# A change to a kernel

A Trainium2 kernel in raw Bass. Each change is traced through the code before it is run; then its result is given, and at the end why.

## The inputs

The reference program's inputs, by name, type and shape:

~~~text
x: float32 [128, 64, 128]
ctx_768: float32 [128, 64, 96]
g_xattn: float32 [2]
g_ffn: float32 [2]
L0_xattn_Wq: float32 [128, 512]
L0_xattn_Wk: float32 [96, 512]
L0_xattn_Wv: float32 [96, 512]
L0_xattn_Wo: float32 [512, 128]
L0_xattn_bo: float32 [128]
L0_ffn_gate_query: float32 [16, 128]
L0_ffn_log_temp: float32 []
L0_ffn_w1: float32 [16, 128, 512]
L0_ffn_b1: float32 [16, 512]
L0_ffn_w2: float32 [16, 512, 128]
L0_ffn_b2: float32 [16, 128]
L1_xattn_Wq: float32 [128, 1024]
L1_xattn_Wk: float32 [96, 1024]
L1_xattn_Wv: float32 [96, 1024]
L1_xattn_Wo: float32 [1024, 128]
L1_xattn_bo: float32 [128]
L1_ffn_Wr: float32 [128, 8]
L1_ffn_br: float32 [8]
L1_ffn_W1: float32 [8, 128, 128]
L1_ffn_b1: float32 [8, 128]
L1_ffn_W2: float32 [8, 128, 128]
L1_ffn_b2: float32 [8, 128]
~~~

## The kernel

This version passes the check below. Parts that the changes do not touch are left out, as marked.

~~~python
from contextlib import ExitStack
import concourse.bass as bass
from concourse import mybir
F32 = mybir.dt.float32
F16 = mybir.dt.float16
U32 = mybir.dt.uint32
I32 = mybir.dt.int32
ALU = mybir.AluOpType
ACT = mybir.ActivationFunctionType
AX = mybir.AxisListType
P = 128
B, N, D, DC = 128, 64, 128, 96
NT = B * N // P
DH = 64
NE, CAP, DFF = 16, 32, 512
FT = DFF // P
ITERS = 6
# ... lines 18 to 20 left out
    def __init__(self, reg, mult, off):
        self.reg, self.mult, self.off = reg, mult, off
# ... lines 23 to 26 left out
    def div(self, g):
        return Step(self.reg, self.mult // g, self.off // g)
    def mod(self, m):
        assert self.reg is None or self.mult % m == 0
        return self.off % m
    def inside(self, n):
        return True if self.reg is not None else 0 <= self.off < n
    def upto(self, n):
        return self if self.reg is not None or self.off <= n else Step(None, 0, n)
    def times(self, k, add=0):
        if self.reg is None:
            return self.off * k + add
        return self.reg * (self.mult * k) + (self.off * k + add)
# ... lines 40 to 43 left out
    def __init__(self, handle, start):
        self.handle, self.start = handle, start
def wait(eng, sem, step, per=1, add=0):
    if isinstance(sem, Counter):
        sem, add = sem.handle, add + sem.start
    if step.reg is None and step.times(per, per + add) <= 0:
        return
    eng.wait_ge(sem, step.times(per, per + add))
# ... lines 52 to 66 left out
def _build(nc, whole, I, out):
    made = {}
    def sb(ctx, name, shape, dt):
        made[name] = made.get(name, 0) + 1
        return ctx.enter_context(nc.sbuf_tensor(f"{name}_{made[name]}", shape, dt))
    def ps(ctx, name, shape, dt):
        made[name] = made.get(name, 0) + 1
        return ctx.enter_context(nc.psum_tensor(f"{name}_{made[name]}", shape, dt))
    def sem(name):
        return nc.alloc_semaphore(name=name)
    class Sems:
        def __init__(self, stage):
            self.stage, self.all = stage, {}
# ... lines 80 to 87 left out
        for to, frm in pairs:
# ... lines 89 to 91 left out
    ident16 = sb(whole, "ident16", [P, P], F16)
    ident32 = sb(whole, "ident32", [P, P], F32)
# ... lines 94 to 97 left out
    zero_col = sb(whole, "zero_col", [P, 1], F32)
    gates = sb(whole, "gates", [P, 4], F32)
    tanh_g = sb(whole, "tanh_g", [P, 4], F32)
    half_g = sb(whole, "half_g", [P, 1], F32)
    stats = sb(whole, "stats", [P, NT, 6], F32)
    mean = sb(whole, "mean", [P, NT], F32)
    rstd = sb(whole, "rstd", [P, NT], F32)
# ... lines 105 to 117 left out
        def _(e):
            n = load_all(e, S0["gates"], [(gates[:, 0:2], I["g_xattn"].partition_broadcast(P)),
                                        (gates[:, 2:4], I["g_ffn"].partition_broadcast(P))])
            e.wait_ge(S0["gates"], n)
            e.wait_ge(S0["zero"], 1)
            e.activation(tanh_g[:], gates[:], ACT.Tanh, bias=zero_col[:]).then_inc(S0["tanh"], 1)
            e.wait_ge(S0["tanh"], 1)
            e.activation(half_g[:], tanh_g[:, 3:4], ACT.Copy, scale=1.0 / TOPK)
        @block.vector
        def _(e):
            e.memset(zero_col[:], 0.0).then_inc(S0["zero"], 1)
            e.memset(eps_col[:], EPS)
            for q in range(4):
                e.memset(block_of_p[32 * q:32 * q + 32, :], float(N * (q % 2)))
            e.wait_ge(S0["iota"], 1)
            e.tensor_scalar(token_of_p[64:P, :], token_of_p[64:P, :], -float(N), None, ALU.add)
# ... lines 134 to 150 left out
            e_dve.tensor_tensor(lo, raw, hi, ALU.subtract).then_inc(s["w_lo"], 1)
# ... lines 152 to 154 left out
    def matmul3(e, to, left, right, start=True, stop=True, **flags):
        three = products((left, right))
        for n, (a, b) in enumerate(three):
            last = e.matmul(to, a, b, start=start and n == 0, stop=stop and n == 2, **flags)
        return last
    def queue_norm_vector(e, s, lnt):
# ... lines 161 to 172 left out
    def queue_norm_scalar(e, s, lnt):
        e.wait_ge(s["v"], 5)
        e.activation(lnt[:, 2, :], lnt[:, 1, :], ACT.Sqrt, bias=eps_col[:], scale=1.0 / D).then_inc(s["sqrt"], 1)
# ... lines 176 to 186 left out
    def norm_statistics(tag):
        s = Sems(tag)
        with ExitStack() as c:
            lnt = sb(c, "lnt", [P, 3, NT], F32)
            with nc.Block() as block:
                @block.vector
                def _(e):
                    queue_norm_vector(e, s, lnt)
                @block.scalar
                def _(e):
                    queue_norm_scalar(e, s, lnt)
        s.close()
    def fold_weights(s, G, raw, wqT, wkT, wvT, AT, Bw, psW, psA, psB):
# ... lines 200 to 232 left out
        def scalar(e):
            for g in range(G):
# ... lines 235 to 237 left out
                e.activation(wqT[:], psW[:, 0], ACT.Copy).then_inc(s["wT_scalar"], 1)
                e.activation(wkT[:], psW[:, 1, :, 0:DC], ACT.Copy).then_inc(s["wT_scalar"], 1)
                for n, (frm, to) in enumerate(parts(g, 0)):
                    e.wait_ge(s["fold"], 2 * g + n + 1)
                    e.activation(to, frm, ACT.Copy).then_inc(s["fold_hi"], 1)
        def vector(e):
            for g in range(G):
                e.wait_ge(s["wT"], g + 1)
                if g:
                    e.wait_ge(s["fold"], 2 * g)
                e.tensor_copy(wvT[:], psW[:, 2, :, 0:DC]).then_inc(s["wT_vector"], 1)
                for n, ((frm, to), (_, hi)) in enumerate(zip(parts(g, 1), parts(g, 0))):
# ... lines 250 to 256 stand in the diff
        with ExitStack() as c:
            AT = sb(c, "AT", [DC, 2, G, 8, D], F16)
            Bw = sb(c, "Bw", [DC, 2, G, 2, 4, D], F16)
            bo_rep = sb(c, "bo_rep", [P, D], F32)
# ... lines 261 to 266 stand in the diff
                wqT = sb(cw, "wqT", [P, 4, P], F32)
                wkT = sb(cw, "wkT", [P, 4, DC], F32)
                wvT = sb(cw, "wvT", [P, 4, DC], F32)
# ... lines 270 to 275 stand in the diff
                fold_tensor, fold_scalar, fold_vector = fold_weights(
                    s, G, (raw[:, 0, :], raw[0:DC, 1, :], raw[0:DC, 2, :], raw_o),
                    wqT, wkT, wvT, AT, Bw, psW, psA, psB)
                with nc.Block() as block:
                    @block.sync
                    def _(e):
                        load_all(e, s["w"], weights + [(bo_rep[:], bo.partition_broadcast(P))])
                        if first:
# ... lines 284 to 291 stand in the diff
                    @block.scalar
                    def _(e):
                        if not first:
                            queue_norm_scalar(e, s, lnt)
                        fold_scalar(e)
                        if first:
                            queue_norm_scalar(e, s, lnt)
                    @block.vector
                    def _(e):
# ... lines 301 to 308 left out
                        e.wait_ge(s["rstd"], 1)
                        e.scalar_tensor_tensor(nmr[:], mean[:], -1.0, rstd[:], ALU.mult, ALU.mult)
            cT = sb(c, "cT", [DC, 2, 2, P], F16)
            xn = sb(c, "xna", [P, 2, D], F32)
            xT = sb(c, "xTa", [P, 2, P], F32)
# ... lines 314 to 329 left out
            psX = psXC[:, 0:P]
# ... lines 331 to 333 left out
            class Unit:
                def __init__(self, j, k):
                    self.j = j - k
                    self.on = self.j.inside(U)
                    self.par = self.j.mod(2)
                    self.g = self.j.mod(2 * G) % G
                    self.t, self.tp = self.j.div(G), (self.j.mod(2 * G) // G) % 2
                    self.opens, self.closes = self.on and self.g == 0, self.on and self.g == G - 1
            def ring(t, tp):
                return (t - tp).div(2)
            with nc.Block() as block:
                @block.sync
# ... lines 346 to 351 stand in the diff
                            wait(e, s["ct"], a.t)
                            e.dma_start(context_T[bass.ds(a.t.value, 1)].rearrange("o p k -> p (o k)"),
                                        cT[:, a.tp].rearrange("p h t -> p (h t)")).then_inc(s[f"stored{a.tp}"], 16)
                        else:
                            wait(e, s["Vb"], a.j - G - 1)
# ... lines 357 to 363 stand in the diff
                @block.tensor
                def _(e):
                    def body(j):
# ... lines 367 to 375 left out
                        def keys(a, b):
# ... lines 377 to 381 left out
                            last.then_inc(s[f"U{b}"], 1)
                        if a.opens:
                            wait(e, s["ln"], a.t)
                            wait(e, s["ct" if first else "xt"], a.t - 1)
                            e.transpose(psX, xn[:, a.tp, :], ident32[:]).then_inc(s["X"], 1)
# ... lines 387 to 438 left out
                def _(e):
                    def body(j):
# ... lines 441 to 449 left out
                        if a.opens:
                            wait(e, s["X"], a.t - 2)
                            e.activation(xn[:, a.tp, :], tile_of(a.t, x), ACT.Identity, bias=column_of(a.t, nmr),
                                         scale=column_of(a.t, rstd)).then_inc(s["ln"], 1)
# ... lines 454 to 465 left out
                        if first and a.on:
# ... lines 467 to 469 left out
                            e.activation(cT[:, a.tp], psC, ACT.Copy).then_inc(s["ct"], 1)
# ... lines 471 to 476 left out
                        if a.on:
                            wait(e, s["S"], a.j - 2)
                            for b in range(2):
                                wait(e, s[f"U{b}"], a.j)
                                e.activation(u[:, a.par, 4 * b:4 * b + 4].rearrange("p h l -> p (h l)"),
                                             psU[:, b, :], ACT.Copy).then_inc(s[f"uc{b}"], 1)
                    pipeline(e, body, 0, U + 2, 4, U, 4)
                @block.gpsimd
                def _(e):
                    def body(j):
# ... lines 487 to 497 left out
                        if a.opens:
                            wait(e, s["ln"], a.t)
                            e.tensor_tensor(tile_of(a.t, x), tile_of(a.t, x), bo_rep[:], ALU.add).then_inc(s["bo"], 1)
                        if a1.on:
                            wait(e, s["rden"], a1.j)
# ... lines 503 to 508 stand in the diff
                    def body(j):
                        a, a1, a2, a3 = (Unit(j, k) for k in range(4))
                        def value_lo(a, b, name):
                            wait(e, s["vh" + name], a.j)
                            e.tensor_tensor(vB[:, a.par, 1, b].rearrange("p k d -> p (k d)"), psV[:, b, :],
                                            vB[:, a.par, 0, b].rearrange("p k d -> p (k d)"), ALU.subtract)\
                             .then_inc(s["vl" + name], 1)
                        if a1.on:
                            wait(e, s["exp"], a1.j)
                            wait(e, s["mul"], a1.j - 2)
                            e.tensor_reduce(den[:, a1.par, :], E[:, a1.par], AX.X, ALU.add).then_inc(s["den"], 1)
                            wait(e, s["den"], a1.j)
                            e.reciprocal(rden[:, a1.par, :], den[:, a1.par, :]).then_inc(s["rden"], 1)
# ... lines 522 to 526 left out
                        if a.on:
                            wait(e, s["S"], a.j)
                            e.tensor_reduce(top[:], psS[:], AX.X, ALU.max).then_inc(s["max"], 1)
                            wait(e, s["max"], a.j)
                            wait(e, s["plo"], a.j - 2)
                            e.tensor_tensor(E[:, a.par], psS[:], top[:].unsqueeze(2).broadcast_to([P, 8, N]),
                                            ALU.subtract).then_inc(s["sub"], 1)
# ... lines 534 to 536 left out
                        if a1.on:
                            value_lo(a1, 0, "a")
                        if a2.closes:
                            wait(e, s["PV"], a2.j)
                            wait(e, s["bo"], a2.t)
                            e.scalar_tensor_tensor(tile_of(a2.t, x), psY[:, 0:D], gate, tile_of(a2.t, x),
# ... lines 543 to 758 stand in the diff
                            chosen = k0 * ROUNDS + 4 * r
                            taken = k0 * (ROUNDS - 1) + 4 * r
                            left = [lg[:, k0 + k, :] if r == 0 else row[:, k, :] for k in range(4)]
# ... lines 762 to 781 left out
                def _(e):
                    for k in range(NE):
                        e.wait_ge(s["idx"], k // 4 + 1)
                        for q in range(4):
                            e.matmul(psG[32 * q:32 * q + 32, k, :], vals[:, k, :], ident32[:, q::4],
                                     start=True, stop=True)
                            last = e.matmul(psI[32 * q:32 * q + 32, k, :], idx32[:, k, :], ident32[:, q::4],
# ... lines 789 to 796 stand in the diff
        ROWS = GB * CAP
        RT = ROWS // P
        NG = B // GB
        with ExitStack() as c:
            ones = sb(c, "ones", [64, P], F16)
            xnf = sb(c, "xnfe", [P, 2, D], F32)
            xn = sb(c, "xne", [P, 2, 2, D], F16)
# ... lines 804 to 817 left out
                def _(e):
                    for n in seeded.values():
                        e.sem_inc(n.handle, n.start)
                @block.vector
                def _(e):
                    e.memset(ones[:], 1.0)
            def flat(G, per, i, mult, off):
                reg = 0 if isinstance(G, int) else G * per
                if isinstance(G, int):
                    off += G * per
                if i is not None:
                    reg = reg + i * mult
                return Step(None, 0, off) if isinstance(reg, int) else Step(reg, 1, off)
            class At:
                def __init__(self, G, e, i=None):
                    self.G, self.e, self.i = G, e, i
                    self.par = e % 2
                    self.fixed = isinstance(G, int)
                    self.j = flat(G, NE, i, 4, e)
                    self.k, self.bp = (e + 1) // 2, (e + 1) % 2
                    self.t = flat(G, GT, i, 2, GT + self.k)
# ... lines 839 to 872 left out
            with nc.Block() as block:
                @block.tensor
                def _(e):
# ... lines 876 to 893 left out
                    def body(a):
# ... lines 895 to 952 left out
                def _(e):
# ... lines 954 to 964 left out
                    def body(a):
# ... lines 966 to 980 left out
                        for ft in range(FT):
                            if ft == 2:
                                others()
                            if a.has(1):
# ... lines 985 to 987 left out
                                e.activation(g32[:, ft, :], psH[:, ft, :], ACT.Gelu_apprx_tanh,
                                             bias=b1T[:, bass.ds(a.expert(1) * FT + ft, 1)]).then_inc(s["gelu"], 1)
# ... lines 990 to 996 left out
                def _(e):
# ... lines 998 to 1063 left out
                    def residual(G):
                        wait(e, seeded["A"], At(G, NE - 1).j)
                        for q in range(2):
                            xs = x[:].rearrange("p (t h) d -> p t h d", h=2)[:, bass.ds(G * RT, RT), q, :]
                            last = e.scalar_tensor_tensor(xs, psA[:, q], gate, xs, ALU.mult, ALU.add)
# ... lines 1069 to 1074 left out
    def routed(tag, so):
        norm_statistics(tag + "n")
        s = Sems(tag)
        with ExitStack() as c:
# ... lines 1079 to 1122 left out
                    def _(e):
                        e.iota(i8[:], [[1, NE1]], base=0, channel_multiplier=0,
                               allow_small_or_imprecise_dtypes=True).then_inc(s["i8"], 1)
# ... lines 1126 to 1128 left out
                    def _(e):
                        e.wait_ge(s["var"], 1)
                        e.activation(sd[:, 0:1], mv[:, 1:2], ACT.Sqrt, bias=eps_col[:]).then_inc(s["sd"], 1)
                        e.wait_ge(s["c"], 64)
                        split(e, None, s, 0, *parts[0])
                        e.wait_ge(s["ln0"], 1)
                        split(e, None, s, 1, *parts[1])
                        e.wait_ge(s["w"], 32)
                        split(e, None, s, 2, *parts[2])
                        split(e, None, s, 3, *parts[3])
# ... lines 1139 to 1195 left out
            TS = 2
            BK = 2 * TS * TOPK
            STEPS = NT // TS
            xnf = sb(c, "xnfr", [P, 2, TS, D], F32)
            xn = sb(c, "xnr", [P, 2, 2, TS, D], F16)
            xT = sb(c, "xTr", [P, 2, 2, TS * P], F16)
# ... lines 1202 to 1205 left out
            psX = ps(c, "psXr", [P, 2, TS, P], F16)
# ... lines 1207 to 1210 left out
            with nc.Block() as block:
                @block.tensor
                def _(e):
# ... lines 1214 to 1218 left out
                    def body(j):
# ... lines 1220 to 1259 left out
                def _(e):
                    def body(j):
# ... lines 1262 to 1276 left out
                def _(e):
                    def body(j):
# ... lines 1279 to 1289 left out
                        if (j + 2).inside(STEPS):
                            par = (j + 2).mod(2)
                            wait(e, s["x_hi"], j + 2)
                            e.tensor_tensor(xn[:, par, 1], xnf[:, par], xn[:, par, 0], ALU.subtract)\
                             .then_inc(s["x_lo"], 1)
                        if (j + 1).inside(STEPS):
                            wait(e, s["X"], j + 1)
                            e.tensor_copy(xT[:, (j + 1).mod(2)], psX[:].rearrange("p h k t -> p h (k t)"))\
                             .then_inc(s["xT"], 1)
                        if j.inside(STEPS):
                            wait(e, s["H"], j)
                            wait(e, s["gelu"], j - 1)
                            bias = b1s[:, bass.ds(j.times(2 * TS), 2 * TS), :].rearrange("p b k -> p (b k)")
                            e.tensor_tensor(a32[:], psH[:, j.mod(2)], bias.unsqueeze(2).broadcast_to([P, BK, N]),
                                            ALU.add).then_inc(s["bias"], 1)
                        if (j - 3).inside(STEPS):
# ... lines 1306 to 1308 left out
                            e.scalar_tensor_tensor(xs, psZ[:, t.mod(2), 0:TS, :], half_g[:], xs,
                                                   ALU.mult, ALU.add).then_inc(s["res"], 1)
                        if (j + 3).inside(STEPS):
                            par = (j + 3).mod(2)
                            wait(e, s["x_lo"], j + 1)
# ... lines 1314 to 1317 left out
                            last.then_inc(s["ln"], 1)
                    pipeline(e, body, -3, STEPS + 3, 6, STEPS - 4, 2)
                @block.sync
                def _(e):
                    for k in range(0, NT, 8):
                        e.wait_ge(s["res"], (k + 8) // TS)
                        e.dma_start(ov[:, k:k + 8, :], x[:, k:k + 8, :]).then_inc(so, 16)
# ... lines 1325 to 1333 stand in the diff
_OUTS = [((B, N, D), "float32")]
def kernel(**inputs):
    import numpy as _np
# ... lines 1337 to 1347 left out
    shape, dtype = _OUTS[0]
# ... lines 1349 to 1352 left out
~~~

## The check

Each version is built for the chip and then run in the instruction-level simulator with its race detector on. The run must end, and the outputs must be finite and agree with the reference within bounds. A version can fail by a data race, a semaphore race, a deadlock, NaN or inf, wrong values, a read of memory that it has not written, or a refusal by the build. The simulator fills memory that was never written with NaN and refuses most reads of bytes that still belong to an earlier tile.

## Change 1, to the kernel above

~~~diff
--- before.py
+++ after.py
@@ -250,7 +250,8 @@
                     e.wait_ge(s["fold_hi"], 2 * g + n + 1)
                     e.tensor_tensor(to, frm, hi, ALU.subtract).then_inc(s["fold_lo"], 1)
         return tensor, scalar, vector
-    def attention(tag, G, Wq, Wk, Wv, Wo, bo, gate, first=False):
+    def attention(tag, G, Wq, Wk, Wv, Wo, bo, gate, ew=None):
+        first = ew is not None
         U = NT * G
         INNER = 512 * G
         s = Sems(tag)
@@ -261,6 +262,16 @@
             nmr = sb(c, "nmr", [P, NT], F32)
             if first:
                 ctx32 = sb(c, "ctx32", [P, NT, DC], F32)
+                rawe = sb(c, "rawe", [P, 2, DFF], F32)
+                w1v = I["L0_ffn_w1"].rearrange("e d f -> d e f")
+                w2v = I["L0_ffn_w2"].rearrange("e (k p) d -> p e k d", p=P)
+                def load_w1(e, n):
+                    e.dma_start(rawe[:, 0], w1v[:, bass.ds(n.value, 1), :].rearrange("d e f -> d (e f)"))\
+                     .then_inc(s["ew1"], 16)
+                def load_w2(e, n):
+                    e.dma_start(rawe[:, 1].rearrange("p (k d) -> p k d", d=D),
+                                w2v[:, bass.ds(n.value, 1)].rearrange("p e k d -> p (e k) d"))\
+                     .then_inc(s["ew2"], 16)
             with ExitStack() as cw:
                 lnt = sb(cw, "lnt", [P, 3, NT], F32)
                 raw = sb(cw, "raw", [P, 4, INNER], F32)
@@ -270,6 +281,9 @@
                 psW = ps(cw, "psW", [P, 3, 4, P], F32)
                 psA = ps(cw, "psA", [P, 2, 512], F32)
                 psB = ps(cw, "psB", [P, 2, 512], F32)
+                if first:
+                    raw_b2 = sb(cw, "raw_b2", [64, NE * D], F32)
+                    hi_b2 = sb(cw, "hi_b2", [64, NE * D], F16)
                 raw_o = raw[:, 3, :].rearrange("p (k d) -> p k d", d=D)
                 weights = [(raw[:, 0, :], Wq), (raw[0:DC, 1, :], Wk), (raw[0:DC, 2, :], Wv),
                            (raw_o, Wo.rearrange("(k p) d -> p k d", p=P))]
@@ -284,8 +298,33 @@
                             load_x(e, s)
                             for t in range(0, NT, 16):
                                 e.dma_start(ctx32[:, t:t + 16, :], cv[:, t:t + 16, :]).then_inc(s[f"c{t}"], 16)
+                            with nc.allow_non_contiguous_dma("a small bias, transposed once"):
+                                e.dma_start(ew.b1T[:], I["L0_ffn_b1"].rearrange("e (k p) -> p (e k)", p=P))\
+                                 .then_inc(s["b1"], 16)
+                            e.dma_start(ew.gq[:], I["L0_ffn_gate_query"]).then_inc(s["gq"], 16)
+                            e.dma_start(ew.temp[:, 0:1], I["L0_ffn_log_temp"].partition_broadcast(P))\
+                             .then_inc(s["temp"], 16)
+                            e.wait_ge(s["b2_zero"], 2)
+                            for r in (0, 32):
+                                e.dma_start(raw_b2[r:r + 1, :], I["L0_ffn_b2"].rearrange("e d -> (e d)").unsqueeze(0))\
+                                 .then_inc(s["b2"], 16)
                             for t in range(0, NT, 16):
                                 e.wait_ge(s[f"c{t}"], 16)
+                            for name in ("b1", "gq", "temp"):
+                                e.wait_ge(s[name], 16)
+                    @block.gpsimd
+                    def _(e):
+                        if first:
+                            b2_flat = ew.b2[:].rearrange("p e d -> p (e d)")
+                            e.memset(raw_b2[:], 0.0).then_inc(s["b2_zero"], 1)
+                            e.memset(b2_flat, 0.0).then_inc(s["b2_zero"], 1)
+                            e.wait_ge(s["b2_zero"], 2)
+                            e.wait_ge(s["b2"], 32)
+                            e.tensor_copy(hi_b2[:], raw_b2[:]).then_inc(s["b2_hi"], 1)
+                            e.wait_ge(s["b2_hi"], 1)
+                            e.tensor_copy(b2_flat[0:1], hi_b2[0:1]).then_inc(s["b2_pair"], 1)
+                            e.wait_ge(s["b2_pair"], 1)
+                            e.tensor_tensor(b2_flat[32:33], raw_b2[32:33], hi_b2[32:33], ALU.subtract)
                     @block.tensor
                     def _(e):
                         fold_tensor(e)
@@ -346,6 +385,16 @@
                 def _(e):
                     def body(j):
                         a = Unit(j, 0)
+                        if first and a.par == 0:
+                            turn = a.j.mod(4)
+                            if turn == 0:
+                                n = a.j.div(4)
+                                wait(e, s["ew_lo"], n, 2, -1)
+                                load_w2(e, n)
+                            elif (a.j + 2).inside(U):
+                                n = (a.j - 2).div(4) + 1
+                                wait(e, s["ew_lo"], n, 2, -2)
+                                load_w1(e, n)
                         if not a.opens:
                             return
                         if first:
@@ -357,7 +406,9 @@
                             e.dma_start(cT[:, a.tp].rearrange("p h t -> p (h t)"),
                                         context_T[bass.ds(a.t.value, 1)].rearrange("o p k -> p (o k)"))\
                              .then_inc(s[f"ctx{a.tp}"], 16)
-                    pipeline(e, body, 0, U, 4, U, 4)
+                    if first:
+                        load_w1(e, Step(None, 0, 0))
+                    pipeline(e, body, 0, U, 4, U - 4, 4)
                     if first:
                         for tp in range(2):
                             e.wait_ge(s[f"stored{tp}"], 16 * NT // 2)
@@ -503,6 +554,17 @@
                             e.tensor_tensor(E[:, a1.par], E[:, a1.par],
                                             rden[:, a1.par, :].unsqueeze(2).broadcast_to([P, 8, N]), ALU.mult)\
                              .then_inc(s["mul"], 1)
+                        if first and a.on:
+                            turn = a.j.mod(4)
+                            n = (a.j - turn).div(4)
+                            w = ew.w1 if turn < 2 else ew.w2.rearrange("p h e k d -> p h e (k d)")
+                            hi, lo = (w[:, hl, bass.ds(n.value, 1), :].rearrange("p e f -> p (e f)") for hl in range(2))
+                            if turn % 2 == 0:
+                                wait(e, s["ew1" if turn == 0 else "ew2"], n, 16)
+                                e.tensor_copy(hi, rawe[:, turn // 2]).then_inc(s["ew_hi"], 1)
+                            else:
+                                wait(e, s["ew_hi"], n, 2, turn // 2 - 1)
+                                e.tensor_tensor(lo, rawe[:, turn // 2], hi, ALU.subtract).then_inc(s["ew_lo"], 1)
                     pipeline(e, body, 0, U + 2, 4, U, 4)
                 @block.vector
                 def _(e):
@@ -543,216 +605,215 @@
                                                    ALU.mult, ALU.add).then_inc(s["res"], 1)
                     pipeline(e, body, 0, U + 3, 4, U, 4)
         s.close()
-    def expert_choice(tag, gate):
-        norm_statistics(tag + "n")
+    class ExpertWeights:
+        def __init__(self, c):
+            self.w1 = sb(c, "ew1", [P, 2, NE, DFF], F16)
+            self.w2 = sb(c, "ew2", [P, 2, NE, FT, D], F16)
+            self.b1T = sb(c, "eb1T", [P, NE * FT], F32)
+            self.b2 = sb(c, "eb2", [64, NE, D], F16)
+            self.gq = sb(c, "gq32", [NE, D], F32)
+            self.temp = sb(c, "temp", [P, 3], F32)
+    def expert_choice(tag, gate, ew):
         with ExitStack() as c:
-            w1 = sb(c, "ew1", [P, 2, NE, DFF], F16)
-            w2 = sb(c, "ew2", [P, 2, NE, FT, D], F16)
             idx16 = sb(c, "idx16", [P, NE * CAP], F16)
             gate_slot = sb(c, "gate_slot", [P, NE, 32], F32)
             tok_slot = sb(c, "tok_slot", [P, NE, 32], F32)
-            b1T = sb(c, "eb1T", [P, NE * FT], F32)
-            b2 = sb(c, "eb2", [64, NE, D], F16)
-            select_tokens(tag + "s", w1, w2, idx16, gate_slot, tok_slot, b1T, b2)
-            run_experts(tag + "e", gate, w1, w2, idx16, gate_slot, tok_slot, b1T, b2)
-    def select_tokens(tag, w1, w2, idx16, gate_slot, tok_slot, b1T, b2):
+            select_tokens(tag + "s", ew, idx16, gate_slot, tok_slot)
+            run_experts(tag + "e", gate, ew, idx16, gate_slot, tok_slot)
+    def select_tokens(tag, ew, idx16, gate_slot, tok_slot):
         s = Sems(tag)
+        temp = ew.temp
         with ExitStack() as c:
             lg = sb(c, "lg", [P, NE, N], F32)
+            rs = sb(c, "rs", [P, N], F32)
+            lg_dram = nc.dram_tensor("gate_logits", [B, NE, N], F32).ap()
+            rs_dram = nc.dram_tensor("token_scale", [NT, P], F32).ap()
             with ExitStack() as cl:
-                gq32 = sb(cl, "gq32", [P, NE], F32)
-                gq = sb(cl, "gq", [P, 2, NE], F16)
                 LT = 4
                 STEPS = NT // LT
-                xnf = sb(cl, "xnf", [P, 2, LT, D], F32)
-                xn = sb(cl, "xn", [P, 2, 2, LT, D], F16)
-                xT = sb(cl, "xTs", [P, 2, 2, LT * P], F16)
-                L = sb(cl, "L", [NE, NT * P], F32)
+                lnt = sb(cl, "lnt", [P, 3, NT], F32)
+                rsT = sb(cl, "rsT", [NT, P], F32)
+                gsum = sb(cl, "gsum", [NE, 2], F32)
+                gqc = sb(cl, "gqc", [NE, D], F32)
+                gq = sb(cl, "gq", [P, 2, NE], F16)
+                xh = sb(cl, "xh", [P, 2, 2, LT, D], F16)
+                xT = sb(cl, "xTs", [P, 2, 2, LT, P], F16)
+                L = sb(cl, "L", [P, 2, P], F32)
                 psX = ps(cl, "psXs", [P, 2, 2, LT, P], F16)
-                psL = ps(cl, "psL", [NE, 2, LT * P], F32)
+                psL = ps(cl, "psL", [P, 2, 512], F32)
+                psG = ps(cl, "psG", [P, 512], F32)
                 with nc.Block() as block:
                     @block.sync
                     def _(e):
-                        with nc.allow_non_contiguous_dma("a small weight, transposed once"):
-                            e.dma_start(gq32[:], I["L0_ffn_gate_query"].rearrange("e d -> d e")).then_inc(s["gq"], 16)
-                        wait(e, s["l"], Step(None, 0, STEPS - 1))
-                        for k in range(NE):
-                            e.dma_start(lg[:, k, :], L[k:k + 1].rearrange("e (b n) -> e b n", n=N))\
-                             .then_inc(s["lg"], 16)
-                        e.wait_ge(s["lg"], 16 * NE)
+                        e.wait_ge(s["rsT"], 1)
+                        e.dma_start(rs_dram, rsT[:]).then_inc(s["rs_out"], 16)
+                        e.wait_ge(s["rs_out"], 16)
+                        e.dma_start(rs[:], rs_dram.rearrange("t (b n) -> (t b) n", n=N)).then_inc(s["rs"], 16)
+                        for j in range(STEPS):
+                            e.wait_ge(s["l"], j + 1)
+                            for k in range(LT):
+                                t = LT * j + k
+                                e.dma_start(lg_dram[2 * t:2 * t + 2].rearrange("b e n -> e b n"),
+                                            L[32 * k:32 * k + NE, j % 2, :].rearrange("e (b n) -> e b n", n=N))\
+                                 .then_inc(s[f"lg_out{j % 2}"], 16)
+                        for par in range(2):
+                            e.wait_ge(s[f"lg_out{par}"], 16 * LT * STEPS // 2)
+                        e.dma_start(lg[:], lg_dram).then_inc(s["lg"], 16)
+                        e.wait_ge(s["lg"], 16)
+                        e.wait_ge(s["rs"], 16)
                     @block.tensor
                     def _(e):
-                        def body(j):
-                            if (j + 1).inside(STEPS):
-                                par = (j + 1).mod(2)
-                                wait(e, s["x_lo"], j + 1)
-                                wait(e, s["xT"], j - 1)
-                                for hl in range(2):
-                                    for k in range(LT):
-                                        last = e.transpose(psX[:, par, hl, k, :], xn[:, par, hl, k, :], ident16[:])
-                                last.then_inc(s["X"], 1)
-                            if j.inside(STEPS):
-                                par = j.mod(2)
-                                if j.reg is None:
-                                    wait(e, s["gq_lo"], Step(None, 0, 0))
-                                wait(e, s["xT"], j)
-                                wait(e, s["l"], j - 2)
-                                matmul3(e, psL[:, par], (gq[:, 0, :], gq[:, 1, :]),
-                                        (xT[:, par, 0, :], xT[:, par, 1, :])).then_inc(s["L"], 1)
-                        pipeline(e, body, -1, STEPS, 2, STEPS - 2, 2)
+                        def logits(j):
+                            par = j % 2
+                            e.wait_ge(s["xT"], j + 1)
+                            if j >= 2:
+                                e.wait_ge(s["l"], j - 1)
+                            for n, (gl, xl) in enumerate(((0, 0), (0, 1), (1, 0))):
+                                for k in range(LT):
+                                    last = e.matmul(psL[32 * k:32 * k + NE, par, 0:P], gq[:, gl, :], xT[:, par, xl, k, :],
+                                                    start=n == 0, stop=n == 2)
+                            last.then_inc(s["L"], 1)
+                        e.wait_ge(s["gqc"], 1)
+                        e.transpose(psG[:, 0:NE], gqc[:], ident32[0:NE, 0:NE]).then_inc(s["gqT"], 1)
+                        for j in range(STEPS):
+                            par = j % 2
+                            e.wait_ge(s["x_lo"], j + 1)
+                            if j >= 2:
+                                e.wait_ge(s["xT"], j - 1)
+                            for hl in range(2):
+                                for k in range(LT):
+                                    last = e.transpose(psX[:, par, hl, k, :], xh[:, par, hl, k, :], ident16[:])
+                            last.then_inc(s["X"], 1)
+                            if j == 0:
+                                e.wait_ge(s["gq_lo"], 1)
+                            if j == 2:
+                                e.wait_ge(s["rstd"], 1)
+                                e.wait_ge(s["gq_lo"], 1)
+                                e.transpose(psG[0:NT, P:2 * P], rstd[:], ident32[:]).then_inc(s["rT"], 1)
+                            if j >= 1:
+                                logits(j - 1)
+                        logits(STEPS - 1)
                     @block.scalar
                     def _(e):
-                        e.wait_ge(s["gq"], 16)
-                        e.activation(gq[:, 0, :], gq32[:], ACT.Copy).then_inc(s["gq_hi"], 1)
-                        def body(j):
-                            if (j + 2).inside(STEPS):
-                                par = (j + 2).mod(2)
-                                wait(e, s["ln"], j + 2)
-                                wait(e, s["X"], j)
-                                e.activation(xn[:, par, 0], xnf[:, par], ACT.Copy).then_inc(s["x_hi"], 1)
-                            if j.inside(STEPS):
-                                wait(e, s["L"], j)
-                                e.activation(L[:, bass.ds(j.times(LT * P), LT * P)], psL[:, j.mod(2)], ACT.Copy)\
-                                 .then_inc(s["l"], 1)
-                        pipeline(e, body, -2, STEPS, 2, STEPS - 2, 2)
+                        def hi(j):
+                            if j >= 2:
+                                e.wait_ge(s["X"], j - 1)
+                            e.activation(xh[:, j % 2, 0], x[:, LT * j:LT * j + LT, :], ACT.Copy).then_inc(s["x_hi"], 1)
+                        def out(j):
+                            e.wait_ge(s["L"], j + 1)
+                            if j >= 2:
+                                e.wait_ge(s[f"lg_out{j % 2}"], 16 * LT * (j // 2))
+                            e.activation(L[:, j % 2], psL[:, j % 2, 0:P], ACT.Copy).then_inc(s["l"], 1)
+                        hi(0)
+                        queue_norm_scalar(e, s, lnt)
+                        e.wait_ge(s["gqT"], 1)
+                        e.activation(gq[:, 0, :], psG[:, 0:NE], ACT.Copy).then_inc(s["gq_hi"], 1)
+                        hi(1)
+                        e.activation(temp[:, 1:2], temp[:, 0:1], ACT.Exp, bias=zero_col[:], scale=-1.0).then_inc(s["rt"], 1)
+                        for j in range(STEPS):
+                            if j + 2 < STEPS:
+                                hi(j + 2)
+                            if j == 2:
+                                e.wait_ge(s["rT"], 1)
+                                e.activation(rsT[:], psG[0:NT, P:2 * P], ACT.Copy).then_inc(s["rsT"], 1)
+                            out(j)
                     @block.gpsimd
                     def _(e):
-                        def body(j):
-                            par = j.mod(2)
-                            wait(e, s["x_hi"], j)
-                            e.tensor_tensor(xn[:, par, 1], xnf[:, par], xn[:, par, 0], ALU.subtract)\
+                        for j in range(STEPS):
+                            e.wait_ge(s["x_hi"], j + 1)
+                            e.tensor_tensor(xh[:, j % 2, 1], x[:, LT * j:LT * j + LT, :], xh[:, j % 2, 0], ALU.subtract)\
                              .then_inc(s["x_lo"], 1)
-                        pipeline(e, body, 0, STEPS, 2, STEPS - 2, 2)
                     @block.vector
                     def _(e):
+                        e.tensor_reduce(gsum[:, 0:1], ew.gq[:], AX.X, ALU.add).then_inc(s["gsum"], 1)
+                        e.wait_ge(s["gsum"], 1)
+                        e.tensor_scalar(gsum[:, 1:2], gsum[:, 0:1], -1.0 / D, None, ALU.mult).then_inc(s["gmean"], 1)
+                        e.wait_ge(s["gmean"], 1)
+                        e.tensor_scalar(gqc[:], ew.gq[:], gsum[:, 1:2], None, ALU.add).then_inc(s["gqc"], 1)
+                        queue_norm_vector(e, s, lnt)
                         e.wait_ge(s["gq_hi"], 1)
-                        e.tensor_tensor(gq[:, 1, :], gq32[:], gq[:, 0, :], ALU.subtract).then_inc(s["gq_lo"], 1)
-                        def body(j):
-                            if (j + 3).inside(STEPS):
-                                par = (j + 3).mod(2)
-                                wait(e, s["x_lo"], j + 1)
-                                for k in range(LT):
-                                    t = (j + 3).times(LT, k)
-                                    last = e.tensor_scalar(xnf[:, par, k], x[:, bass.ds(t, 1), :]
-                                                           .rearrange("p o d -> p (o d)"),
-                                                           mean[:, bass.ds(t, 1)], rstd[:, bass.ds(t, 1)],
-                                                           ALU.subtract, ALU.mult)
-                                last.then_inc(s["ln"], 1)
-                            if (j + 1).inside(STEPS):
-                                par = (j + 1).mod(2)
-                                wait(e, s["X"], j + 1)
-                                wait(e, s["L"], j - 1)
-                                e.tensor_copy(xT[:, par], psX[:, par].rearrange("p h k t -> p h (k t)"))\
-                                 .then_inc(s["xT"], 1)
-                        pipeline(e, body, -3, STEPS, 2, STEPS - 4, 2)
+                        e.tensor_tensor(gq[:, 1, :], psG[:, 0:NE], gq[:, 0, :], ALU.subtract).then_inc(s["gq_lo"], 1)
+                        for j in range(STEPS):
+                            e.wait_ge(s["X"], j + 1)
+                            if j >= 2:
+                                e.wait_ge(s["L"], j - 1)
+                            e.tensor_copy(xT[:, j % 2], psX[:, j % 2]).then_inc(s["xT"], 1)
+                        e.wait_ge(s["rs"], 16)
+                        e.wait_ge(s["rt"], 1)
+                        e.tensor_scalar(rs[:], rs[:], temp[:, 1:2], None, ALU.mult).then_inc(s["rs_t"], 1)
+                        e.wait_ge(s["lg"], 16)
+                        e.wait_ge(s["rs_t"], 1)
+                        e.tensor_tensor(lg[:], lg[:], rs[:].unsqueeze(1).broadcast_to([P, NE, N]), ALU.mult)
             z = sb(c, "z", [P, NE, N], F32)
             m = sb(c, "m", [P, N], F32)
             total = sb(c, "total", [P, N], F32)
-            temp = sb(c, "temp", [P, 3], F32)
             ROUNDS = CAP // 8
             row = sb(c, "row", [P, 4, N], F32)
             i32 = sb(c, "i32", [P, NE, CAP], U32)
             vals = sb(c, "vals", [P, NE, CAP], F32)
             idx32 = sb(c, "idx32", [P, NE, CAP], F32)
-            raw = sb(c, "rawe", [P, 2, 4, DFF], F32)
-            raw_b2 = sb(c, "raw_b2", [64, NE * D], F32)
-            hi_b2 = sb(c, "hi_b2", [64, NE * D], F16)
             psG = ps(c, "psG", [P, NE, 32], F32)
             psI = ps(c, "psI", [P, NE, 32], F32)
-            w1v = I["L0_ffn_w1"].rearrange("e d f -> d e f")
-            w2v = I["L0_ffn_w2"].rearrange("e (k p) d -> p e k d", p=P)
             with nc.Block() as block:
-                @block.sync
-                def _(e):
-                    e.dma_start(temp[:, 0:1], I["L0_ffn_log_temp"].partition_broadcast(P)).then_inc(s["temp"], 16)
-                    with nc.allow_non_contiguous_dma("a small bias, transposed once"):
-                        e.dma_start(b1T[:], I["L0_ffn_b1"].rearrange("e (k p) -> p (e k)", p=P)).then_inc(s["b1"], 16)
-                    e.wait_ge(s["b2_zero"], 2)
-                    for r in (0, 32):
-                        e.dma_start(raw_b2[r:r + 1, :], I["L0_ffn_b2"].rearrange("e d -> (e d)").unsqueeze(0))\
-                         .then_inc(s["b2"], 16)
-                    for k in range(8):
-                        if k >= 2:
-                            e.wait_ge(s["w_lo"], k - 1)
-                        g = 4 * (k % 4)
-                        if k < 4:
-                            e.dma_start(raw[:, k % 2], w1v[:, g:g + 4, :]).then_inc(s[f"raw{k % 2}"], 16)
-                        else:
-                            e.dma_start(raw[:, k % 2].rearrange("p e (k d) -> p e k d", d=D),
-                                        w2v[:, g:g + 4]).then_inc(s[f"raw{k % 2}"], 16)
-                    e.wait_ge(s["b1"], 16)
-                @block.gpsimd
-                def _(e):
-                    b2_flat = b2[:].rearrange("p e d -> p (e d)")
-                    e.memset(raw_b2[:], 0.0).then_inc(s["b2_zero"], 1)
-                    e.memset(b2_flat, 0.0).then_inc(s["b2_zero"], 1)
-                    e.wait_ge(s["b2_zero"], 2)
-                    e.wait_ge(s["b2"], 32)
-                    e.tensor_copy(hi_b2[:], raw_b2[:]).then_inc(s["b2_hi"], 1)
-                    e.wait_ge(s["b2_hi"], 1)
-                    e.tensor_copy(b2_flat[0:1], hi_b2[0:1]).then_inc(s["b2_pair"], 1)
-                    e.wait_ge(s["b2_pair"], 1)
-                    e.tensor_tensor(b2_flat[32:33], raw_b2[32:33], hi_b2[32:33], ALU.subtract)\
-                     .then_inc(s["b2_pair"], 1)
-                    e.wait_ge(s["b2_pair"], 2)
-                    for k in range(8):
-                        g = 4 * (k % 4)
-                        to = [w1[:, hl, g:g + 4, :] if k < 4 else
-                              w2[:, hl, g:g + 4].rearrange("p e k d -> p e (k d)") for hl in range(2)]
-                        e.wait_ge(s[f"raw{k % 2}"], 16 * (k // 2 + 1))
-                        e.tensor_copy(to[0], raw[:, k % 2]).then_inc(s["w_hi"], 1)
-                        e.wait_ge(s["w_hi"], k + 1)
-                        e.tensor_tensor(to[1], raw[:, k % 2], to[0], ALU.subtract).then_inc(s["w_lo"], 1)
                 views = []
                 for n, order in ((N, "p e n -> p n e"), (NE, "p e n -> p e n")):
                     halves = []
                     for hf in range(2):
                         q = slice(hf * n // 2, hf * n // 2 + n // 2)
-                        tv, zv = (v[:].rearrange(order)[:, q, :] for v in (lg, z))
-                        halves.append((tv, zv, m[:, q],
-                                       m[:, q].unsqueeze(2).broadcast_to([P, n // 2, NE * N // n]), total[:, q]))
+                        shape = [P, n // 2, NE * N // n]
+                        halves.append(tuple(v[:].rearrange(order)[:, q, :] for v in (lg, z))
+                                      + (m[:, q], m[:, q].unsqueeze(2).broadcast_to(shape),
+                                         total[:, q], total[:, q].unsqueeze(2).broadcast_to(shape)))
                     views.append(halves)
                 @block.scalar
                 def _(e):
-                    e.wait_ge(s["temp"], 16)
-                    e.activation(temp[:, 1:2], temp[:, 0:1], ACT.Exp, bias=zero_col[:]).then_inc(s["et"], 1)
-                    with e.Fori(0, ITERS) as i:
-                        j = Step(i, 1, 0)
+                    for axis, halves in enumerate(views):
+                        for hf, (tv, zv, mx, mb, tot, tb) in enumerate(halves):
+                            e.wait_ge(s[f"z{axis}"], hf + 1)
+                            e.activation(zv, zv, ACT.Exp, bias=zero_col[:]).then_inc(s[f"e{axis}"], 1)
+                        if axis == 0:
+                            for hf, (tv, zv, mx, mb, tot, tb) in enumerate(halves):
+                                e.wait_ge(s["s0"], hf + 1)
+                                e.activation(tot, tot, ACT.Ln, bias=zero_col[:]).then_inc(s["l0"], 1)
+                @block.vector
+                def _(e):
+                    for axis, halves in enumerate(views):
+                        for tv, zv, mx, mb, tot, tb in halves:
+                            e.tensor_reduce(mx, tv, AX.X, ALU.max).then_inc(s[f"m{axis}"], 1)
+                        for hf, (tv, zv, mx, mb, tot, tb) in enumerate(halves):
+                            e.wait_ge(s[f"m{axis}"], hf + 1)
+                            e.tensor_tensor(zv, tv, mb, ALU.subtract).then_inc(s[f"z{axis}"], 1)
+                        for hf, (tv, zv, mx, mb, tot, tb) in enumerate(halves):
+                            e.wait_ge(s[f"e{axis}"], hf + 1)
+                            e.tensor_reduce(tot, zv, AX.X, ALU.add).then_inc(s[f"s{axis}"], 1)
+                        if axis == 0:
+                            for hf, (tv, zv, mx, mb, tot, tb) in enumerate(halves):
+                                e.wait_ge(s["l0"], hf + 1)
+                                e.tensor_tensor(mx, mx, tot, ALU.add).then_inc(s["u0"], 1)
+                            for hf, (tv, zv, mx, mb, tot, tb) in enumerate(halves):
+                                e.wait_ge(s["u0"], hf + 1)
+                                e.tensor_tensor(tv, tv, mb, ALU.subtract).then_inc(s["t0"], 1)
+                            e.wait_ge(s["t0"], 2)
+                        else:
+                            for hf, (tv, zv, mx, mb, tot, tb) in enumerate(halves):
+                                e.wait_ge(s["s1"], hf + 1)
+                                e.reciprocal(tot, tot).then_inc(s["r1"], 1)
+                            for hf, (tv, zv, mx, mb, tot, tb) in enumerate(halves):
+                                e.wait_ge(s["r1"], hf + 1)
+                                e.tensor_tensor(tv, zv, tb, ALU.mult).then_inc(s["p"], 1)
+                            e.wait_ge(s["p"], 2)
+                    for k in range(ITERS - 1):
                         for axis, halves in enumerate(views):
-                            for hf, (tv, zv, mx, mb, tot) in enumerate(halves):
-                                wait(e, s[f"z{axis}"], j, 2, hf - 1)
-                                e.activation(zv, zv, ACT.Exp, bias=zero_col[:]).then_inc(s[f"e{axis}"], 1)
-                            for hf, (tv, zv, mx, mb, tot) in enumerate(halves):
-                                wait(e, s[f"s{axis}"], j, 2, hf - 1)
-                                e.activation(tot, tot, ACT.Ln, bias=zero_col[:]).then_inc(s[f"l{axis}"], 1)
-                    e.wait_ge(s["t1"], 2 * ITERS)
-                    e.activation(lg[:], lg[:], ACT.Exp, bias=zero_col[:]).then_inc(s["aff"], 1)
-                @block.vector
-                def _(e):
-                    e.wait_ge(s["et"], 1)
-                    e.reciprocal(temp[:, 2:3], temp[:, 1:2]).then_inc(s["rt"], 1)
-                    e.wait_ge(s["rt"], 1)
-                    e.tensor_scalar(lg[:], lg[:], temp[:, 2:3], None, ALU.mult).then_inc(s["t"], 1)
-                    e.wait_ge(s["t"], 1)
-                    with e.Fori(0, ITERS) as i:
-                        j = Step(i, 1, 0)
-                        for axis, halves in enumerate(views):
-                            for tv, zv, mx, mb, tot in halves:
-                                e.tensor_reduce(mx, tv, AX.X, ALU.max).then_inc(s[f"m{axis}"], 1)
-                            for hf, (tv, zv, mx, mb, tot) in enumerate(halves):
-                                wait(e, s[f"m{axis}"], j, 2, hf - 1)
-                                e.tensor_tensor(zv, tv, mb, ALU.subtract).then_inc(s[f"z{axis}"], 1)
-                            for hf, (tv, zv, mx, mb, tot) in enumerate(halves):
-                                wait(e, s[f"e{axis}"], j, 2, hf - 1)
-                                e.tensor_reduce(tot, zv, AX.X, ALU.add).then_inc(s[f"s{axis}"], 1)
-                            for hf, (tv, zv, mx, mb, tot) in enumerate(halves):
-                                wait(e, s[f"l{axis}"], j, 2, hf - 1)
-                                e.tensor_tensor(mx, mx, tot, ALU.add).then_inc(s[f"u{axis}"], 1)
-                            for hf, (tv, zv, mx, mb, tot) in enumerate(halves):
-                                wait(e, s[f"u{axis}"], j, 2, hf - 1)
-                                e.tensor_tensor(tv, tv, mb, ALU.subtract).then_inc(s[f"t{axis}"], 1)
-                            wait(e, s[f"t{axis}"], j, 2)
-                    e.wait_ge(s["aff"], 1)
+                            done = 4 * k + 2 * axis
+                            for tv, zv, mx, mb, tot, tb in halves:
+                                e.tensor_reduce(tot, tv, AX.X, ALU.add).then_inc(s["ps"], 1)
+                            for hf, (tv, zv, mx, mb, tot, tb) in enumerate(halves):
+                                e.wait_ge(s["ps"], done + hf + 1)
+                                e.reciprocal(tot, tot).then_inc(s["pr"], 1)
+                            for hf, (tv, zv, mx, mb, tot, tb) in enumerate(halves):
+                                e.wait_ge(s["pr"], done + hf + 1)
+                                e.tensor_tensor(tv, tv, tb, ALU.mult).then_inc(s["p"], 1)
+                            e.wait_ge(s["p"], done + 4)
                     for k0 in range(0, NE, 4):
                         for r in range(ROUNDS):
                             eight = slice(8 * r, 8 * r + 8)
@@ -789,8 +850,9 @@
                                             start=True, stop=True)
                     last.then_inc(s["slots"], 1)
         s.close()
-    def run_experts(tag, gate, w1, w2, idx16, gate_slot, tok_slot, b1T, b2):
+    def run_experts(tag, gate, ew, idx16, gate_slot, tok_slot):
         s = Sems(tag)
+        w1, w2, b1T, b2 = ew.w1, ew.w2, ew.b1T, ew.b2
         seeded = {n: Counter(s[n], 16) for n in ("xadd", "A")}
         GB = 16
         GT = GB * N // P
@@ -1325,9 +1387,11 @@
                     e.wait_ge(so, 16 * NT // 8)
         s.close()
     S0.close()
-    attention("a0", 1, I["L0_xattn_Wq"], I["L0_xattn_Wk"], I["L0_xattn_Wv"], I["L0_xattn_Wo"],
-              I["L0_xattn_bo"], tanh_g[:, 0:1], first=True)
-    expert_choice("m", tanh_g[:, 2:3])
+    with ExitStack() as c:
+        ew = ExpertWeights(c)
+        attention("a0", 1, I["L0_xattn_Wq"], I["L0_xattn_Wk"], I["L0_xattn_Wv"], I["L0_xattn_Wo"],
+                  I["L0_xattn_bo"], tanh_g[:, 0:1], ew)
+        expert_choice("m", tanh_g[:, 2:3], ew)
     attention("a1", 2, I["L1_xattn_Wq"], I["L1_xattn_Wk"], I["L1_xattn_Wv"], I["L1_xattn_Wo"],
               I["L1_xattn_bo"], tanh_g[:, 1:2])
     routed("r", sem("out"))
~~~

### Trace

1. The hunks in order.
 - `attention` takes `ew`; `rawe` [P,2,512] F32 with `load_w1`/`load_w2`, semaphores `ew1`, `ew2`.
 - `raw_b2`, `hi_b2` move into the fold scope; sync loads `b1T`, `gq`, `temp`, `b2`; a gpsimd block splits b2.
 - Sync loop streams one expert per four units; its steady bound becomes `U - 4`.
 - Gpsimd loop splits `rawe` into `ew.w1`, `ew.w2` (`ew_hi`, `ew_lo`).
 - `ExpertWeights`; `norm_statistics` goes from `expert_choice`.
 - `select_tokens`: logits from raw x with a centred query, `psX`, `psL` [P,2,512], `psG`, DRAM trips `lg_dram`, `rs_dram`.
 - Sinkhorn: one log iteration, then five by reciprocal.
 - `run_experts` unpacks `ew`; the caller holds `ew` over both stages.

2. Space. `ew` holds 32768 + 32768 + 256 + 4096 + 512 + 12 bytes, about 69 KiB. With x (32), `ctx32` (24), `rawe` (4), AT and Bw (8) and fold scratch of about 25 KiB, the fold stage stands near 165 KiB of about 208. Unseen loop buffers replace the fold scratch; the visible ones are small. PSUM in the logits stage: `psX` 4096 B is two banks, `psL` two, `psG` one, so five of eight.

3. Expert streaming, U = 64, G = 1. Sync first issues `load_w1(0)`. At j=0, turn 0, `wait(e, s["ew_lo"], n, 2, -1)` needs ew_lo >= 1, which gpsimd gives at j=1. Does this block a store that unit 1 needs? Sync's store of ct 0 frees `cT[:,0]`, which unit 2 reuses; gpsimd j=1 needs ln of t=1 and rden of unit 0, not unit 2. No cycle shows in the printed lines.
 At j=2, n=1, `wait(..., n, 2, -2)` needs 2: gpsimd's j=3, which needs w2(0), issued at sync j=0. The following wait at j=4 needs 3, from gpsimd j=5, after w1(1) was issued at j=2. At j=60, n=15, wait 31, from gpsimd j=61. At j=62 `(a.j + 2).inside(U)` is false because the tail is static; that is what `U - 4` provides.

4. Reuse of `rawe`. w2(n) overwrites half 1 after 2n+1, while lo of w2(n-1) was number 2n. w1(n) waits for 2n, while lo of w1(n-1) was 2n-1. Turn 1 waits ew_hi 2n+1 and turn 3 waits 2n+2. DMA waits are 16n+16, with one load per semaphore in flight. Half 0 and half 1 are each read only after the full 16. Covered by these counts.

5. `mod(4)` with a register: the assert needs mult divisible by 4. `Unit` already calls `j.mod(2 * G)` with G=2 under an unroll of 4, so the multiplier has that factor. `ew.w2.rearrange` acts on the handle without `[:]`; `tensor.rearrange` is the documented form, so nothing printed refuses it.

6. b2 and the small loads. Both memsets precede the two DMAs through `b2_zero` >= 2; `hi_b2` follows b2 >= 32; `b2_flat[32:33]` follows b2_pair. Sync waits `b1`, `gq`, `temp` at 16 each, so `ew.gq` and `ew.temp` are complete before the next stage reads them.

7. Statistics. Removing `norm_statistics` removes its writes of `mean` and `rstd`. `queue_norm_vector` and `queue_norm_scalar` now run in the logits block; the `run_experts` stage starts after it. PE takes `rstd` after `rstd` >= 1. The body of the vector half is left out.

8. Logits pipeline. Scalar: hi(0), norm, gq_hi, hi(1). PE j=0: transposes, then gq_lo; j=1: logits(0); j=2: rstd transpose, logits(1). Scalar j=2 issues `rsT` before out(2), and out(2) waits lg_out0 >= 64. Sync needs rsT first, then stores the four j=0 rows, so no circle. STEPS = 16; the last out(15) needs lg_out1 >= 448, seven batches of 64, matching j = 1..13. `xh` reuse: X >= j-1; `xT` reuse: L >= j-1; `psL` reuse: l >= j-1. Banks alternate by parity; in `psG` the second transpose waits gq_lo, after both readers.

9. PSUM groups: for n, for k, output `psL[32 * k:32 * k + NE, par, 0:P]`. The four k groups share a bank but lie in four quadrants, so each start clears only its own bits, as the Trainium skill's PSUM page states for zero regions. Starts 0/32/64/96 are legal.

10. What does the evacuation read? `e.activation(L[:, j % 2], psL[:, j % 2, 0:P], ACT.Copy)` takes all 128 partitions. NE = 16, so matmuls write 0-15, 32-47, 64-79 and 96-111. Partitions 16-31, 48-63, 80-95 and 112-127 of `psL` are read too. Is there a memset of `psL`, or another writer? None: its only writers are the matmuls of `logits`. The PSUM page says the inactive partitions of a written quadrant get the bit set while the data stays untouched. Those 64 partitions hold whatever attention's PSUM tensors left, or the NaN fill where nothing wrote. The DMA takes only `L[32 * k:32 * k + NE]`, so the values never reach an output, but the read itself happens at j=0 on every schedule.

11. DRAM trips. `rs_out` and both `lg_out` totals (512 each) are awaited before the reads back; vector waits `rs`, `rt`, `rs_t`, `lg`. Centring the query removes the mean, and rstd times exp(-log_temp) is applied afterwards: the same logits.

12. Sinkhorn counts. Axis 1 of the first iteration leaves p = 2. For k=0, axis 0, ps and pr need 1, 2 and p needs 4; k=4, axis 1: done = 18, p >= 22, equal to 2 + 20. The first log pass bounds each token's largest entry away from zero, so the reciprocals stay finite. The removed `aff` wait is replaced by this p wait on the same engine.

13. Weighing. Ordering, counts and space close. The full-partition read of `psL` is the one access without a writer for half its bytes, certain on every schedule. If the simulator checks these PSUM bytes by owner, or they still hold NaN, it stops there; if finite leftovers are tolerated, the discarded rows do no harm. The forecast is a refused read of unwritten or stale PSUM, with a pass as the main alternative.

Verdict before the run: it reads memory that it has not written, or goes out of bounds (chance of passing: 42 in 100).

### Result

The version read memory that it had not written, or went out of bounds.

~~~text
RuntimeError: Attempt to read data for psum tensor psL_1 (id: 11) accessed memory that's potentially conflicting with
  - psV_1 (line 74, 
~~~

## Trying a fix

Step 10 of the trace found this fault. The refused tensor, `psL_1`, is the buffer whose full-partition evacuation that step questions; the conflicting `psV_1` is the earlier owner of its bytes. The message is cut after line 74, the printed `psum_tensor` call in `ps`.

~~~diff
--- before.py
+++ after.py
@@ -651,5 +651,5 @@
                         e.dma_start(rs[:], rs_dram.rearrange("t (b n) -> (t b) n", n=N)).then_inc(s["rs"], 16)
                         for j in range(STEPS):
-                            e.wait_ge(s["l"], j + 1)
+                            e.wait_ge(s["l"], LT * (j + 1))
                             for k in range(LT):
                                 t = LT * j + k
@@ -668,5 +668,5 @@
                             e.wait_ge(s["xT"], j + 1)
                             if j >= 2:
-                                e.wait_ge(s["l"], j - 1)
+                                e.wait_ge(s["l"], LT * (j - 1))
                             for n, (gl, xl) in enumerate(((0, 0), (0, 1), (1, 0))):
                                 for k in range(LT):
@@ -704,5 +704,7 @@
                             if j >= 2:
                                 e.wait_ge(s[f"lg_out{j % 2}"], 16 * LT * (j // 2))
-                            e.activation(L[:, j % 2], psL[:, j % 2, 0:P], ACT.Copy).then_inc(s["l"], 1)
+                            for k in range(LT):
+                                rows = slice(32 * k, 32 * k + NE)
+                                e.activation(L[rows, j % 2], psL[rows, j % 2, 0:P], ACT.Copy).then_inc(s["l"], 1)
                         hi(0)
                         queue_norm_scalar(e, s, lnt)
~~~

Each evacuation now reads exactly the 16 partitions that one matmul group wrote, and the stores read just those rows of `L`. Four increments per step make `l` end at 64, with both waits scaled by `LT`: step 2 of the PE waits for 4, all of step 0. No space is added. The remaining risk is a second fault in the Sinkhorn or selection code, or in the left-out norm code, never reached in the failed run. Chance of passing: 80 in 100.

The patched version passed the check.

The run confirms that reading each strip's own 16 partitions satisfies the check; the patched version was not run on a chip. The patch cures the read and adds no order, but splits one copy per step into four. The forecast's "never reached in the failed run" is false of the norm code: `queue_norm_vector` precedes `gq_lo`, which `logits(0)` needs before `out(0)`. The PE's wait for 4 is in `logits(2)`, called at j=3.

## Why change 1 failed

The rule comes from the stated check: most reads of bytes that still belong to an earlier tensor are refused, even if the values are later discarded. Before the change `psL` was [NE, 2, LT * P] and its matmul filled every partition of it, so the copy read only written bytes.

On a chip the stale rows would be copied into `L`, but its only reader, the DMA of `L[32 * k:32 * k + NE, ...]`, leaves them out. By the code, only the checker objects.

The trace in hindsight. Step 10 decided it: it set the written partitions against the 128 read, at j=0. The message settles the doubt left open in steps 10 and 13: the checker objects by owner, so neither NaN nor tolerated leftovers applies. Step 3's absence of a cycle and step 7's vector half rest partly on left-out lines. The patched version keeps the printed streaming, Sinkhorn and space arrangements and passes, so the check found no fault in those.

To carry over. When a change leaves parts of an on-chip tensor unwritten, as when narrow matmul outputs are packed into 32-partition strips of one PSUM tensor, compare the bytes written with the bytes that each read covers, even where later code discards the extra rows.
